# A change to a kernel

A Trainium2 kernel in Tile. Each change is traced through the code before it is run; then its result is given, and at the end why.

## The inputs

From the reference program:

~~~python
kernel_name = 'mk_decoder_postln_d1_seqx_r8_986c12'
~~~

The reference program's inputs, by name, type and shape:

~~~text
x: float32 [8, 128, 512]
ctx_4096: float32 [8, 128, 512]
mask_BxSxS2_ff0: float32 [8, 128, 128]
L0_attn_w_qkv: float32 [1536, 512]
L0_attn_b_qkv: float32 [1536]
L0_attn_w_out: float32 [512, 512]
L0_attn_b_out: float32 [512]
L0_xattn_wq: float32 [512, 4096]
L0_xattn_wk: float32 [512, 1024]
L0_xattn_wv: float32 [512, 1024]
L0_xattn_wo: float32 [4096, 512]
L0_ffn_gate_w: float32 [512, 8]
L0_ffn_up_w: float32 [512, 1024]
L0_ffn_down_w: float32 [1024, 512]
L0_ffn_fc1_w: float32 [512, 256]
L0_ffn_fc2_w: float32 [256, 512]
L0_ffn_expert_w: float32 [256, 256]
L0_ffn_ln_gamma: float32 [512]
L0_ffn_ln_beta: float32 [512]
~~~

## The kernel

This version passes the check below.

~~~python
from contextlib import ExitStack
import numpy as np
import concourse.bass as bass
import concourse.tile as tile
from concourse import mybir
from concourse._compat import with_exitstack
F32 = mybir.dt.float32
F32R = mybir.dt.float32r
BF16 = mybir.dt.bfloat16
AF = mybir.ActivationFunctionType
ALU = mybir.AluOpType
PSUM = bass.MemoryType.PSUM
DRAM = bass.MemoryType.DRAM
P = 128
B, S, D = 8, 128, 512
NT = B * S
KC = D // P
NH, HD = 32, 16
NG, GH = 8, 4
EPS = 1e-5
def bc(ap, axis, n):
    v = ap.unsqueeze(axis)
    shape = list(v.shape)
    shape[axis] = n
    return v.broadcast_to(shape)
@with_exitstack
def decoder_layer(ctx: ExitStack, tc: tile.TileContext, a, out):
    nc = tc.nc
    const = ctx.enter_context(tc.tile_pool(name="const", bufs=1))
    stage = ctx.enter_context(tc.tile_pool(name="stage", bufs=4))
    act = ctx.enter_context(tc.tile_pool(name="act", bufs=4))
    tok = ctx.enter_context(tc.tile_pool(name="tok", bufs=9))
    small = ctx.enter_context(tc.tile_pool(name="small", bufs=4))
    dram = ctx.enter_context(tc.tile_pool(name="scratch", bufs=1, space=DRAM))
    ps = ctx.enter_context(tc.tile_pool(name="ps", bufs=1, space=PSUM))
    nc.scalar.preload_act_table_set("natural_log_exp_and_others")
    eps = const.tile([P, 1], F32, name="eps")
    nc.vector.memset(eps, EPS)
    def col(name, src, n):
        t = const.tile([P, n], F32, name=name)
        nc.sync.dma_start(out=t, in_=src)
        return t
    def row(pool, name, src):
        t = pool.tile([P, D], F32, name=name)
        nc.sync.dma_start(out=t, in_=src.partition_broadcast(P))
        return t
    def f(t):
        return t.bitcast(F32)
    def split(src, hi, lo, lo_eng=None):
        nc.scalar.copy(hi, src)
        (lo_eng or nc.vector).tensor_tensor(lo, src, f(hi), ALU.subtract)
    def load_split(src, hi, lo, lo_eng=None, shape=None):
        shape = list(shape or src.shape)
        r = stage.tile([P, 512], F32, tag="raw", name="raw")
        n = 1
        for s in shape[1:]:
            n *= s
        v = r[:, :n]
        if len(shape) == 3:
            v = v.rearrange("p (a b) -> p a b", a=shape[1])
        nc.sync.dma_start(out=v, in_=src)
        split(v, hi, lo, lo_eng or nc.gpsimd)
    def mm3(po, pairs):
        n = len(pairs)
        for i, ((wh, wl), (xh, xl)) in enumerate(pairs):
            nc.tensor.matmul(po, wh, xh, start=i == 0, stop=False)
            nc.tensor.matmul(po, wh, xl, start=False, stop=False)
            nc.tensor.matmul(po, wl, xh, start=False, stop=i == n - 1)
    def psum(tag, bufs, n=512):
        return ps.tile([P, n], F32, tag=tag, bufs=bufs, name=f"ps_{tag}")
    def feature_major(src, pool, tag, bufs, halves, hf):
        hi = pool.tile([P, KC, 512], F32R, tag=tag, bufs=bufs, name="xT_h")
        lo = pool.tile([P, KC, 512], F32R, tag=tag, bufs=bufs, name="xT_l")
        for kc in range(KC):
            load_split(
                src[kc * P : (kc + 1) * P, hf * 512 : (hf + 1) * 512],
                hi[:, kc, :],
                lo[:, kc, :],
                nc.vector,
            )
        halves.append((hi, lo))
    def rstd_of(mv, name):
        v = mv[:, 1:2]
        r = small.tile([P, 1], F32, tag="rs0", name=f"{name}_r0")
        nc.scalar.activation(r, v, AF.Ln, bias=eps)
        nc.scalar.activation(r, r, AF.Exp, scale=-0.5)
        ve = small.tile([P, 1], F32, tag="rs1", name=f"{name}_ve")
        nc.vector.tensor_scalar(ve, v, EPS, -0.5, ALU.add, ALU.mult)
        t = small.tile([P, 1], F32, tag="rs2", name=f"{name}_t")
        nc.vector.tensor_scalar(t, r, r, ve, ALU.mult, ALU.mult)
        o = small.tile([P, 1], F32, tag="rs3", name=f"{name}_r")
        nc.vector.tensor_scalar(o, t, 1.5, r, ALU.add, ALU.mult)
        return o
    def moments(src, name):
        st = small.tile([P, 6], F32, tag="bst", name=f"{name}_st")
        nc.vector.bn_stats(st, src)
        mv = small.tile([P, 2], F32, tag="bmv", name=f"{name}_mv")
        nc.vector.bn_aggr(mv, st)
        return mv[:, 0:1], rstd_of(mv, name)
    def layernorm(dst, src, name):
        mean, r = moments(src, name)
        nc.vector.tensor_scalar(dst, src, mean, r, ALU.subtract, ALU.mult)
    def transpose4(src, tag, bufs):
        pt = psum(tag, bufs)
        for c in range(4):
            nc.tensor.transpose(pt[:, c * P : (c + 1) * P], src[:, c * P : (c + 1) * P], ident)
        return pt.rearrange("p (c n) -> p c n", c=4)
    def transpose_split(src, hi, lo, tag, bufs):
        split(transpose4(src, tag, bufs), hi, lo)
    zero = const.tile([P, 256], BF16, name="zero")
    nc.vector.memset(zero, 0.0)
    pz = psum("w", 1)
    for _ in range(14):
        nc.tensor.matmul(pz[:, 0:256], zero[:, 0:P], zero, start=True, stop=True)
    kscr = dram.tile([NG, 2, P, 512], F32, name="kscr")
    vscr = dram.tile([B, S, NG * P], F32, name="vscr")
    qscr = dram.tile([4, 2, 2, P, 512], F32, name="qscr")
    sscr = dram.tile([4, 2, 2, P, 512], F32, name="sscr")
    def rope(sw, pq, cos, sin, dst):
        nc.scalar.copy(sw[0:64, :], pq[64:128, :])
        nc.scalar.copy(sw[64:128, :], pq[0:64, :])
        v = lambda x: x.rearrange("p (b n) -> p b n", b=4)
        nc.vector.tensor_tensor(v(dst), v(pq), bc(cos, 1, 4), ALU.mult)
        nc.gpsimd.tensor_tensor(v(sw), v(sw), bc(sin, 1, 4), ALU.mult)
        nc.vector.tensor_tensor(dst, dst, sw, ALU.add)
    saw = tc.alloc_tile_pool(name="saw", bufs=1, side="right")
    ce = tc.alloc_tile_pool(name="ce", bufs=1)
    with tc.tile_pool(name="kv", bufs=1) as kv:
        cT, WK, WV = [], [], []
        def load_wk(g):
            wh = kv.tile([P, KC, P], F32R, tag="wk", bufs=16, name="wk_h")
            wl = kv.tile([P, KC, P], F32R, tag="wk", bufs=16, name="wk_l")
            load_split(a["wk"][:, g * P : (g + 1) * P].rearrange("(kc p) n -> p kc n", p=P), wh, wl, nc.vector)
            WK.append((wh, wl))
        def load_wv(c):
            wh = kv.tile([P, KC, 512], F32R, tag="wv", bufs=4, name="wv_h")
            wl = kv.tile([P, KC, 512], F32R, tag="wv", bufs=4, name="wv_l")
            for kc in range(KC):
                load_split(a["wv"][kc * P : (kc + 1) * P, c * 512 : (c + 1) * 512],
                           wh[:, kc, :], wl[:, kc, :], nc.vector)
            WV.append((wh, wl))
        def k_unit(hf, g):
            wh, wl = WK[g]
            pk = psum("a", 2)
            mm3(pk, [((wh[:, kc, :], wl[:, kc, :]), (cT[hf][0][:, kc, :], cT[hf][1][:, kc, :])) for kc in range(KC)])
            t = kv.tile([P, 512], F32, tag="rope_t", bufs=2, name="rope_t")
            rope(kv.tile([P, 512], F32, tag="rope_s", bufs=2, name="rope_s"), pk, cos_k, sin_k, t)
            nc.sync.dma_start(out=kscr[g, hf], in_=t)
        def v_unit(b, c):
            wh, wl = WV[c]
            xh, xl = cT[b // 4]
            sl = slice((b % 4) * P, (b % 4 + 1) * P)
            pv = psum("a", 2)
            mm3(pv, [((xh[:, kc, sl], xl[:, kc, sl]), (wh[:, kc, :], wl[:, kc, :])) for kc in range(KC)])
            vs = kv.tile([P, 512], F32, tag="vs", bufs=3, name="vs")
            nc.scalar.copy(vs, pv)
            nc.sync.dma_start(out=vscr[b, :, c * 512 : (c + 1) * 512], in_=vs)
        load_wk(0)
        feature_major(a["ctxT"], kv, "ctx", 4, cT, 0)
        load_wk(1)
        cos_k = col("cos_k", a["c_cos_k"], S)
        sin_k = col("sin_k", a["c_sin_k"], S)
        load_wv(0)
        for g in range(2, 5):
            load_wk(g)
        load_wv(1)
        for g in range(5, NG):
            load_wk(g)
        feature_major(a["ctxT"], kv, "ctx", 4, cT, 1)
        k_unit(0, 0)
        for g in range(1, NG):
            k_unit(0, g)
            v_unit((g - 1) % 4, (g - 1) // 4)
        k_unit(1, 0)
        v_unit(3, 1)
        for g in range(1, NG):
            k_unit(1, g)
            v_unit(4 + (g - 1) % 4, (g - 1) // 4)
        v_unit(7, 1)
    cos_q = col("cos_q", a["c_cos_q"], S)
    sin_q = col("sin_q", a["c_sin_q"], S)
    ident = col("ident", a["c_ident"], P)
    x1T = []
    x1 = []
    sd = tc.alloc_tile_pool(name="sd", bufs=1, side="right", reuse_waits="tile")
    sa = tc.alloc_tile_pool(name="sa", bufs=1, reuse_waits="tile")
    xT = []
    wv_h = saw.tile([P, KC, 512], F32R, tag="wbig", bufs=2, name="wv_h")
    wv_l = saw.tile([P, KC, 512], F32R, tag="wbig", bufs=2, name="wv_l")
    for kc in range(KC):
        load_split(a["wqkvT"][kc * P : (kc + 1) * P, 2 * D : 3 * D], wv_h[:, kc, :], wv_l[:, kc, :])
    feature_major(a["xT"], act, "act", 4, xT, 0)
    feature_major(a["xT"], act, "act", 4, xT, 1)
    bq = col("bqk", a["b_qkv"][0 : 2 * D].rearrange("(t p) -> p t", p=P), 8)
    bv = row(saw, "bv", a["b_qkv"][2 * D : 3 * D])
    bo = row(sd, "bo", a["b_out"])
    W = {}
    def load_wqk(t):
        W[t] = []
        for j in range(2):
            wh = saw.tile([P, KC, P], F32R, tag="wqk", bufs=4, name="wqk_h")
            wl = saw.tile([P, KC, P], F32R, tag="wqk", bufs=4, name="wqk_l")
            c0 = j * D + t * P
            load_split(a["wqkvT"][:, c0 : c0 + P].rearrange("(kc p) n -> p kc n", p=P), wh, wl)
            W[t].append((wh, wl))
    load_wqk(0)
    NK = 2
    kS = []
    for i in range(NK):
        t = sa.tile([96, 16, 2 * S], F32R, name=f"kS{i}")
        nc.gpsimd.memset(f(t), 0.0)
        kS.append(t)
    def qk_unit(t, hf, j):
        wh, wl = W[t][j]
        pq = psum("a", 2)
        mm3(pq, [((wh[:, kc, :], wl[:, kc, :]), (xT[hf][0][:, kc, :], xT[hf][1][:, kc, :])) for kc in range(KC)])
        h = sa.tile([P, 512], F32R, tag="qk", bufs=4, name="qk_h")
        l = sa.tile([P, 512], F32R, tag="qk", bufs=4, name="qk_l")
        bcol = bq[:, j * 4 + t : j * 4 + t + 1]
        nc.scalar.activation(h, pq, AF.Identity, bias=bcol)
        nc.vector.scalar_tensor_tensor(l, pq, bcol, f(h), ALU.add, ALU.subtract)
        for z, x in enumerate((h, l)):
            nc.sync.dma_start(out=(sscr if j else qscr)[t, hf, z], in_=f(x))
    for j in range(2):
        qk_unit(0, 0, j)
    VW = 32
    V = sa.tile([P, B, NH * 18 + VW - 18], F32, name="V")
    nc.gpsimd.memset(V, 1.0)
    for b in range(B):
        xh, xl = xT[b // 4]
        sl = slice((b % 4) * P, (b % 4 + 1) * P)
        pv = psum("a", 2)
        mm3(pv, [((xh[:, kc, sl], xl[:, kc, sl]), (wv_h[:, kc, :], wv_l[:, kc, :])) for kc in range(KC)])
        v3 = lambda x: x.rearrange("p (h d) -> p h d", h=NH)
        nc.vector.tensor_tensor(v3(V[:, b, 0 : NH * 18])[:, :, 0:16], v3(pv), v3(bv), ALU.add)
    for j in range(2):
        qk_unit(0, 1, j)
    O = [tok.tile([P, D], F32, tag="tok", name="O") for _ in range(B)]
    units = [(t, b) for t in range(4) for b in range(B)]
    AL, QS, KS, PR, PT, OT, OS = {}, {}, {}, {}, {}, {}, {}
    AO = psum("o", 1)
    def load_stack(k):
        t, hf = k // 2, k % 2
        if hf == 0:
            AL[t] = sa.tile([P, 8, S], F32, tag="alibi", bufs=2, name="alibi")
            nc.sync.dma_start(out=AL[t], in_=a["c_alibi"][:, t * 8 : (t + 1) * 8, :])
        qs = sa.tile([96, 4, 512], F32R, tag="qs", bufs=2, name="qs")
        for blk, z in enumerate((0, 0, 1)):
            nc.sync.dma_start(
                out=f(qs)[blk * 32 : blk * 32 + 32],
                in_=qscr[t, hf, z].rearrange("(r j) n -> r j n", j=4))
        QS[t, hf] = qs
        ks = kS[k % NK]
        for blk, z in enumerate((0, 1, 0)):
            for s in range(2):
                p0 = blk * 32 + s * 16
                nc.sync.dma_start(
                    out=f(ks)[p0 : p0 + 16, :, s * S : (s + 1) * S],
                    in_=sscr[t, hf, z, s * 64 : s * 64 + 64].rearrange("(d j) (b n) -> d (j b) n", j=4, b=4))
        KS[t, hf] = ks
    def sA(n):
        t, b = units[n]
        qs, ks, al = QS[t, b // 4], KS[t, b // 4], AL[t]
        nm = small.tile([P, 8], F32, tag="nm", name="nm")
        ns = sa.tile([P, 8, S], F32, tag="ns", bufs=2, name="ns")
        for jj in range(2):
            pS = psum("s", 2)
            for j in range(2):
                nc.tensor.matmul(
                    pS[:, j * 256 : j * 256 + 256], qs[:, jj * 2 + j, (b % 4) * S : (b % 4 + 1) * S],
                    ks[:, (jj * 2 + j) * 4 + b % 4, :], start=True, stop=True)
            for h4 in range(4):
                h = jj * 4 + h4
                nc.vector.tensor_tensor_reduce(
                    ns[:, h, :], pS[:, h4 * S : (h4 + 1) * S], al[:, h, :],
                    -0.25, 3.0e38, ALU.add, ALU.min, nm[:, h : h + 1])
            hs = slice(jj * 4, jj * 4 + 4)
            nc.gpsimd.tensor_tensor(ns[:, hs, :], ns[:, hs, :], bc(nm[:, hs], 2, S), ALU.subtract)
            nc.scalar.activation(ns[:, hs, :], ns[:, hs, :], AF.Exp, scale=-1.0)
        PR[n] = ns
    def sB(n):
        pT = sa.tile([P, 8, S], F32, tag="pT", bufs=2, name="pT")
        for j in range(2):
            sl = slice(j * 4, j * 4 + 4)
            nc.scalar.copy(pT[:, sl, :], transpose4(PR[n][:, sl, :].rearrange("p h n -> p (h n)"), "t", 2))
        PT[n] = pT
    def sC(n):
        t, b = units[n]
        pO = AO[:, 0:256]
        for z in range(2):
            for j in range(4):
                h = z * 4 + j
                c0 = (t * 8 + h) * 18
                nc.tensor.matmul(pO[32 * j : 32 * j + 32, z * S : z * S + S], V[:, b, c0 : c0 + VW], PT[n][:, h, :],
                                 start=True, stop=True)
        oS = sa.tile([P, 256], F32, tag="oS", bufs=2, name="oS")
        nc.scalar.copy(oS, pO)
        OS[n] = oS
    def sE(n):
        t, b = units[n]
        pT = AO[:, 256:512]
        for z in range(2):
            nc.tensor.transpose(pT[:, z * S : z * S + S], OS[n][:, z * S : z * S + S], ident)
        o3 = pT.rearrange("p (h d) -> p h d", d=32)
        rc = small.tile([P, 8], F32, tag="rc", name="rc")
        nc.vector.reciprocal(rc, o3[:, :, 16])
        nc.vector.tensor_tensor(
            O[b][:, t * P : (t + 1) * P].rearrange("p (h d) -> p h d", d=16), o3[:, :, 0:16], bc(rc, 2, 16), ALU.mult)
    WOUT = []
    def load_wout():
        wh = saw.tile([P, KC, 512], F32R, tag="wbig", bufs=2, name="wout_h")
        wl = saw.tile([P, KC, 512], F32R, tag="wbig", bufs=2, name="wout_l")
        for kc in range(KC):
            load_split(a["woutT"][kc * P : (kc + 1) * P, :], wh[:, kc, :], wl[:, kc, :])
        WOUT.extend((wh, wl))
    RES = {}
    def sD0(b):
        res = sd.tile([P, D], F32, tag="res", bufs=2, name="res")
        nc.sync.dma_start(out=res, in_=a["x"][b])
        nc.gpsimd.tensor_tensor(res, res, bo, ALU.add)
        RES[b] = res
    def sD1(b):
        if b % 4 == 0:
            x1T.append((act.tile([P, KC, 512], F32R, tag="act", bufs=4, name="x1T_h"),
                        act.tile([P, KC, 512], F32R, tag="act", bufs=4, name="x1T_l")))
        oh = sd.tile([P, KC, P], F32R, tag="oth", bufs=1, name="oT_h")
        ol = sd.tile([P, KC, P], F32R, tag="otl", bufs=1, name="oT_l")
        transpose_split(O[b], oh, ol, "w", 1)
        OT[b] = oh, ol
    def sD2(b):
        oh, ol = OT[b]
        wh, wl = WOUT
        res = RES[b]
        po = psum("a", 2)
        mm3(po, [((oh[:, kc, :], ol[:, kc, :]), (wh[:, kc, :], wl[:, kc, :])) for kc in range(KC)])
        nc.vector.tensor_tensor(res, po, res, ALU.add)
        xb = tok.tile([P, D], F32, tag="tok", name="x1")
        layernorm(xb, res, "ln1")
        x1.append(xb)
    def sD3(b):
        sl = slice((b % 4) * P, (b % 4 + 1) * P)
        transpose_split(x1[b], x1T[b // 4][0][:, :, sl], x1T[b // 4][1][:, :, sl], "w", 1)
    NU = len(units)
    for k in range(NK):
        load_stack(k)
    def drain(n):
        if 0 <= n - 30 < B:
            sD3(n - 30)
        if 0 <= n - 28 < B:
            sD2(n - 28)
        if 0 <= n - 27 < B:
            sD1(n - 27)
        if 0 <= n - 26 < B:
            sD0(n - 26)
    NUC = NG * B
    POOLS = {"ce": ce}
    KINDS = {
        "wq0": ("ce", 4), "wq1": ("ca", 4), "k": ("ca", 3), "v": ("ca", 6), "ns": ("ca", 3), "pt": ("ca", 4),
        "ot": ("ca", 4), "rope_s": ("ca", 2), "q": ("ca", 10), "wo0": ("ca", 8), "fy": ("ca", 4), "fz": ("ca", 2),
        "wo1": ("cb", 8), "fx": ("cb", 10),
    }
    def ct(kind, name, shape=(P, 512), dtype=F32R):
        pool, n = KINDS[kind]
        return POOLS[pool].tile(list(shape), dtype, tag=kind, bufs=n, name=name)
    WQ = {}
    flip = [0]
    def lo_engine():
        flip[0] += 1
        return nc.vector if flip[0] % 2 and flip[0] < 24 else nc.gpsimd
    def load_wq(g, h):
        kind = "wq0" if h < 2 else "wq1"
        wh, wl = ct(kind, "wq_h", (P, KC, P)), ct(kind, "wq_l", (P, KC, P))
        c0 = (g * GH + h) * P
        load_split(a["wq"][:, c0 : c0 + P].rearrange("(kc p) n -> p kc n", p=P), wh, wl, lo_engine())
        WQ[g, h] = wh, wl
    for n in range(-1, NU + 2):
        if 0 <= n < NU:
            sB(n)
        if n + 1 < NU:
            sA(n + 1)
            t, b = units[n + 1]
            if b == 0 and t < 3:
                load_wqk(t + 1)
            if b == 0 and t == 2:
                load_wout()
            k = t * 2 + b // 4 + NK
            if b % 4 == 3 and k < 8:
                load_stack(k)
        if 0 <= n - 1 < NU:
            sC(n - 1)
        if 0 <= n - 2 < NU:
            sE(n - 2)
        if 0 <= n < NU:
            t, b = units[n]
            if t < 3 and b < 4:
                qk_unit(t + 1, b // 2, b % 2)
        drain(n)
        if n in (20, 22):
            load_wq(0, (n - 20) // 2)
    sa.release()
    ca = tc.alloc_tile_pool(name="ca", bufs=1, reuse_waits="tile")
    POOLS["ca"] = ca
    WO, Q, KV = {}, {}, {}
    CP, CT, CO = {}, {}, {}
    def load_wo(g, h):
        kind = f"wo{g % 2}"
        wh, wl = ct(kind, "wo_h"), ct(kind, "wo_l")
        r0 = (g * GH + h) * P
        load_split(a["wo"][r0 : r0 + P, :], wh, wl, lo_engine())
        WO[g, h] = wh, wl
    def load_kv(u):
        g, hf = u // 2, u % 2
        k = ct("k", "k", (P, 512), F32)
        nc.sync.dma_start(out=k, in_=kscr[g, hf])
        vh = ct("v", "v_h", (P, 4, P), F32R)
        vl = ct("v", "v_l", (P, 4, P), F32R)
        load_split(vscr[hf * 4 : hf * 4 + 4, :, g * P : (g + 1) * P].rearrange("b k n -> k b n"), vh, vl)
        KV[u] = k, vh, vl
    def loads(k):
        if not 0 <= k < NUC:
            return
        u, h = k // 4, k % 4
        if u % 2 == 0:
            load_wq(u // 2, h)
            load_wo(u // 2, h)
        if h == 0:
            load_kv(u)
    def q_unit(k):
        if not 0 <= k < NUC:
            return
        u, h = k // 4, k % 4
        g, hf = u // 2, u % 2
        wh, wl = WQ[g, h]
        pq = psum("a", 2)
        mm3(pq, [((wh[:, kc, :], wl[:, kc, :]), (x1T[hf][0][:, kc, :], x1T[hf][1][:, kc, :])) for kc in range(KC)])
        Q[u, h] = ct("q", "q", dtype=F32)
        rope(ct("rope_s", "rope_s", dtype=F32), pq, cos_q, sin_q, Q[u, h])
    def cA(n):
        if not 0 <= n < NUC:
            return
        u, i = n // 4, n % 4
        b = (u % 2) * 4 + i
        k = KV[u][0]
        sl = slice(i * S, (i + 1) * S)
        mask = ca.tile([P, S], F32, tag="mask", bufs=2, name="mask")
        nc.sync.dma_start(out=mask, in_=a["mask"][b])
        nm = small.tile([P, GH], F32, tag="cnm", name="cnm")
        sm = small.tile([P, GH], F32, tag="csm", name="csm")
        ns = ct("ns", "ns", (P, GH, S), F32)
        pS = psum("s", 2)
        for h in range(GH):
            o = pS[:, h * S : (h + 1) * S]
            nc.tensor.matmul(o, Q[u, h][:, sl], k[:, sl], start=True, stop=True)
            nc.vector.tensor_tensor_reduce(
                ns[:, h, :], o, mask, -1.0, 3.0e38, ALU.add, ALU.min, nm[:, h : h + 1])
        for h in range(GH):
            nc.scalar.activation(ns[:, h, :], ns[:, h, :], AF.Exp, bias=nm[:, h : h + 1], scale=-1.0,
                                 accum_out=sm[:, h : h + 1])
        rc = small.tile([P, GH], F32, tag="crc", name="crc")
        nc.vector.reciprocal(rc, sm)
        nc.vector.tensor_tensor(ns, ns, bc(rc, 2, S), ALU.mult)
        CP[n] = ns
    def cB(n):
        if not 0 <= n < NUC:
            return
        pth = ct("pt", "pt_h", (P, GH, S), F32R)
        ptl = ct("pt", "pt_l", (P, GH, S), F32R)
        transpose_split(CP[n].rearrange("p h n -> p (h n)"), pth, ptl, "t", 2)
        CT[n] = pth, ptl
    def cC(n):
        if not 0 <= n < NUC:
            return
        u, i = n // 4, n % 4
        _, vh, vl = KV[u]
        pth, ptl = CT[n]
        pO = psum("o", 1)
        fl = lambda x: x.rearrange("p h n -> p (h n)")
        mm3(pO, [((vh[:, i, :], vl[:, i, :]), (fl(pth), fl(ptl)))])
        oh = ct("ot", "ot_h", (P, GH, S), F32R)
        ol = ct("ot", "ot_l", (P, GH, S), F32R)
        split(pO, fl(oh), fl(ol))
        CO[n] = oh, ol
    def cD(n):
        if not 0 <= n < NUC:
            return
        u, i = n // 4, n % 4
        b = (u % 2) * 4 + i
        oh, ol = CO[n]
        pw = psum("w", 1)
        mm3(pw, [((oh[:, h, :], ol[:, h, :]), WO[u // 2, h]) for h in range(GH)])
        nc.vector.tensor_tensor(x1[b], pw, x1[b], ALU.add)
    LA, LW = 6, 9
    def pair(kind, name, src, shape=(P, 512)):
        h, l = ct(kind, f"{name}_h", shape), ct(kind, f"{name}_l", shape)
        load_split(src, h, l)
        return h, l
    cols = lambda x, m: x[:, m * P : (m + 1) * P].rearrange("(kc p) n -> p kc n", p=P)
    F1, UP, DN, EF, EX, F2, AFF = [], [], [], [], [], [], []
    def ef_unit():
        eh, el = EX[0]
        for m in range(2):
            pe = psum("a", 2)
            sl = slice(m * P, (m + 1) * P)
            mm3(pe, [((eh[:, kc, sl], el[:, kc, sl]), F2[kc]) for kc in range(2)])
            h, l = ct("fx", "ef_h"), ct("fx", "ef_l")
            split(pe, h, l)
            EF.append((h, l))
    def up_load(m):
        UP.append(pair(("wq0", "wq1", "q", "q")[m // 2], "up", cols(a["up"], m), (P, KC, P)))
    def dn_load(k):
        DN.append(pair(f"wo{k // 4}", "dn", a["down"][k * P : (k + 1) * P, :]))
    def f1_load(m):
        rows = slice(m * 256, (m + 1) * 256)
        fh, fl = ct("fx", "f1_h", (P, 2, 272)), ct("fx", "f1_l", (P, 2, 256))
        load_split(a["fc1"][rows, :].rearrange("(kc p) n -> p kc n", p=P), fh[:, :, 0:256], fl)
        load_split(a["gate"][rows, :].rearrange("(kc p) n -> p kc n", p=P), fh[:, :, 256:264], fh[:, :, 264:272])
        F1.append((fh, fl))
    jobs = {
        42: [lambda: EX.append(pair("fx", "ex", a["expT"].rearrange("(kc p) n -> p kc n", p=P), (P, 2, 256)))],
        43: [lambda: F2.append(pair("fx", "f2", a["fc2"][0:P, :]))],
        44: [lambda: F2.append(pair("fx", "f2", a["fc2"][P : 2 * P, :]))],
        45: [ef_unit],
        47: [lambda: f1_load(0)],
        48: [lambda: f1_load(1)],
    }
    for m in range(4):
        jobs[51 + m] = [lambda m=m: up_load(m)]
        jobs[59 + m] = [lambda m=m: up_load(4 + m), lambda m=m: dn_load(m)]
    x2T = []
    def ln2(b):
        layernorm(x1[b], x1[b], "ln2")
        if b % 4 == 0:
            x2T.append((act.tile([P, KC, 512], F32R, tag="act", bufs=4, name="x2T_h"),
                        act.tile([P, KC, 512], F32R, tag="act", bufs=4, name="x2T_l")))
        sl = slice((b % 4) * P, (b % 4 + 1) * P)
        transpose_split(x1[b], x2T[b // 4][0][:, :, sl], x2T[b // 4][1][:, :, sl], "t", 2)
    load_wq(0, 2)
    load_kv(0)
    load_wq(0, 3)
    for n in range(NU + 2, NU + 7):
        drain(n)
        if n < NU + 6:
            q_unit(n - NU - 2)
    for h in range(2):
        load_wo(0, h)
    sd.release()
    saw.release()
    POOLS["cb"] = tc.alloc_tile_pool(name="cb", bufs=1, reuse_waits="tile")
    for h in range(2, 4):
        load_wo(0, h)
    for k in range(4, LW - 2):
        loads(k)
    for n in range(-2, NUC + 2):
        loads(n + LW)
        cA(n + 1)
        cB(n)
        cD(n - 1)
        cC(n)
        q_unit(n + LA)
        for job in jobs.get(n, []):
            job()
        if n - 2 >= NUC - 8:
            ln2(n - 2 - (NUC - 8))
    for k in range(4, 8):
        dn_load(k)
    gam = ct("fx", "gam", dtype=F32)
    nc.sync.dma_start(out=gam, in_=a["gamma"].partition_broadcast(P))
    bet = ct("fx", "bet", dtype=F32)
    nc.sync.dma_start(out=bet, in_=a["beta"].partition_broadcast(P))
    htags = ["v"] * 6 + ["pt"] * 4 + ["ot"] * 4 + ["k"] * 2
    def up_unit(hf, m):
        xh, xl = x2T[hf]
        wh, wl = UP[m]
        pu = psum("a", 2)
        mm3(pu, [((wh[:, kc, :], wl[:, kc, :]), (xh[:, kc, :], xl[:, kc, :])) for kc in range(KC)])
        r = ct("ns", "relu", (P, 512), F32)
        nc.scalar.activation(r, pu, AF.Relu)
        nc.gpsimd.tensor_tensor(r, r, r, ALU.mult)
        th, tl = htags[2 * m], htags[2 * m + 1]
        hh, hl = ct(th, "h_h"), ct(tl, "h_l")
        split(r, hh, hl)
        return hh, hl
    def lat_unit(hf, i, L):
        xh, xl = x2T[hf]
        sl = slice(i * P, (i + 1) * P)
        pl = psum("o", 1)
        for kc in range(KC):
            fh, fl = F1[kc // 2]
            j = kc % 2
            nc.tensor.matmul(pl[:, 0:272], xh[:, kc, sl], fh[:, j, :], start=kc == 0, stop=False)
            nc.tensor.matmul(pl[:, 0:264], xl[:, kc, sl], fh[:, j, 0:264], start=False, stop=False)
            nc.tensor.matmul(pl[:, 0:256], xh[:, kc, sl], fl[:, j, :], start=False, stop=kc == KC - 1)
        lg = small.tile([P, 8], F32, tag="lg", name="lg")
        nc.scalar.copy(lg, pl[:, 264:272])
        nc.vector.tensor_tensor(lg, pl[:, 256:264], lg, ALU.add)
        top = small.tile([P, 8], F32, tag="top", name="top")
        nc.vector.max(top, lg)
        rs = small.tile([P, 1], F32, tag="rsum", name="rsum")
        nc.vector.tensor_tensor(rs, top[:, 0:1], top[:, 1:2], ALU.add)
        lt = ct("fz", "lat", (P, 256), F32)
        nc.scalar.activation(lt, pl[:, 0:256], AF.Copy, scale=rs)
        pt = psum("t", 2)
        for kc in range(2):
            nc.tensor.transpose(pt[:, kc * P : (kc + 1) * P], lt[:, kc * P : (kc + 1) * P], ident)
        for kc in range(2):
            split(pt[:, kc * P : (kc + 1) * P], L[kc][0][:, sl], L[kc][1][:, sl])
    def out_unit(hf, i, H, L):
        b = hf * 4 + i
        sl = slice(i * P, (i + 1) * P)
        nc.gpsimd.tensor_tensor(x1[b], x1[b], bet, ALU.add)
        pd = psum("s", 2)
        mm3(pd, [((h[:, sl], l[:, sl]), w) for (h, l), w in zip(L + H, EF + DN)])
        mean, r = moments(pd, "ln3")
        z = ct("q", "z", dtype=F32)
        nc.vector.scalar_tensor_tensor(z, pd, mean, gam, ALU.subtract, ALU.mult)
        nc.vector.scalar_tensor_tensor(z, z, r, x1[b], ALU.mult, ALU.add)
        y = ct("rope_s", "y", (P, 512), F32)
        layernorm(y, z, "ln4")
        nc.sync.dma_start(out=out[b], in_=y)
    for hf in range(2):
        L = [(ct("fy", "lat_h"), ct("fy", "lat_l")) for _ in range(2)]
        for i in range(4):
            lat_unit(hf, i, L)
        H = [up_unit(hf, m) for m in range(8)]
        for i in range(4):
            out_unit(hf, i, H, L)
    for pool in (POOLS["cb"], ca, ce):
        pool.release()
def _consts():
    c = {}
    c["c_ident"] = np.eye(P, dtype=np.float32)
    inv = (np.float32(1.0) / np.float32(10000.0) ** (np.arange(0, P, 2, dtype=np.float32) / np.float32(P))).astype(np.float32)
    ang = np.arange(S, dtype=np.float32)[:, None] * inv[None, :]
    cos = np.concatenate([np.cos(ang), np.cos(ang)], -1).T.astype(np.float32)
    sin = np.concatenate([-np.sin(ang), np.sin(ang)], -1).T.astype(np.float32)
    sc = np.float32(1.0 / np.sqrt(np.float64(P)))
    c["c_cos_k"] = np.ascontiguousarray(cos)
    c["c_sin_k"] = np.ascontiguousarray(sin)
    c["c_cos_q"] = np.ascontiguousarray(cos * sc)
    c["c_sin_q"] = np.ascontiguousarray(sin * sc)
    m = np.arange(1, NH + 1, dtype=np.float32) * np.float32(8.0 / NH)
    slopes = (1.0 / np.power(2.0, m.astype(np.float64))).astype(np.float32)
    pos = np.arange(1 - S, 1, dtype=np.float32)
    al = (slopes[:, None] * pos[None, :]).astype(np.float32) * np.float32(4.0)
    causal = np.arange(S)[:, None] >= np.arange(S)[None, :]
    c["c_alibi"] = np.ascontiguousarray(
        np.where(causal[:, None, :], al[None, :, :], np.float32(-4.0e9)).astype(np.float32))
    return c
def kernel(x, ctx_4096, mask_BxSxS2_ff0, L0_attn_w_qkv, L0_attn_b_qkv, L0_attn_w_out, L0_attn_b_out,
           L0_xattn_wq, L0_xattn_wk, L0_xattn_wv, L0_xattn_wo, L0_ffn_gate_w, L0_ffn_up_w, L0_ffn_down_w,
           L0_ffn_fc1_w, L0_ffn_fc2_w, L0_ffn_expert_w, L0_ffn_ln_gamma, L0_ffn_ln_beta):
    import concourse.bacc as _bacc
    from concourse.bass_utils import run_bass_kernel_spmd as _run
    t = lambda v: np.ascontiguousarray(np.asarray(v).T)
    n = lambda v: np.ascontiguousarray(np.asarray(v))
    head = lambda r: r.reshape(4, 4, 2, HD).transpose(0, 2, 3, 1).reshape(-1)
    rows = np.arange(3 * D)
    order = np.concatenate([head(rows[:D]), head(rows[D : 2 * D]), rows[2 * D :]])
    arrays = {
        "x": n(x),
        "xT": t(np.asarray(x).reshape(NT, D)),
        "ctxT": t(np.asarray(ctx_4096).reshape(NT, D)),
        "mask": n(mask_BxSxS2_ff0),
        "wqkvT": t(np.asarray(L0_attn_w_qkv)[order]),
        "b_qkv": n(np.asarray(L0_attn_b_qkv)[order]),
        "woutT": t(L0_attn_w_out),
        "b_out": n(L0_attn_b_out),
        "wq": n(L0_xattn_wq),
        "wk": n(L0_xattn_wk),
        "wv": n(L0_xattn_wv),
        "wo": n(L0_xattn_wo),
        "gate": n(L0_ffn_gate_w),
        "up": n(L0_ffn_up_w),
        "down": n(L0_ffn_down_w),
        "fc1": n(L0_ffn_fc1_w),
        "fc2": n(L0_ffn_fc2_w),
        "expT": t(L0_ffn_expert_w),
        "gamma": n(L0_ffn_ln_gamma),
        "beta": n(L0_ffn_ln_beta),
    }
    arrays.update(_consts())
    nc = _bacc.Bacc("TRN2", target_bir_lowering=False, num_devices=1)
    feed, args = {}, {}
    for name, v in arrays.items():
        feed[f"in_{name}"] = v
        args[name] = nc.dram_tensor(f"in_{name}", v.shape, mybir.dt.from_np(v.dtype), kind="ExternalInput").ap()
    o = nc.dram_tensor("out_0", (B, S, D), F32, kind="ExternalOutput").ap()
    with tile.TileContext(nc, schedule_with_timeline_sim=True) as tc:
        decoder_layer(tc, args, o)
    r = _run(nc, [feed], core_ids=[0])
    return r.results[0]["out_0"]
~~~

## The check

Each version is built for the chip and then run in the instruction-level simulator with its race detector on. The run must end, and the outputs must be finite and agree with the reference within bounds. A version can fail by a data race, a semaphore race, a deadlock, NaN or inf, wrong values, a read of memory that it has not written, or a refusal by the build. The simulator fills memory that was never written with NaN and refuses most reads of bytes that still belong to an earlier tile. Tile gives a tile its slot at its first write; tiles of one tag take their slots in the order in which the code first writes them, while other ready work may be reordered; a deadlock over slots is found when the kernel is built.

## Change 1, to the kernel above

~~~diff
--- before.py
+++ after.py
@@ -226,7 +226,7 @@
     VW = 32
     V = sa.tile([P, B, NH * 18 + VW - 18], F32, name="V")
     nc.gpsimd.memset(V, 1.0)
-    for b in range(B):
+    def vs_unit(b):
         xh, xl = xT[b // 4]
         sl = slice((b % 4) * P, (b % 4 + 1) * P)
         pv = psum("a", 2)
@@ -235,15 +235,15 @@
         nc.vector.tensor_tensor(v3(V[:, b, 0 : NH * 18])[:, :, 0:16], v3(pv), v3(bv), ALU.add)
     for j in range(2):
         qk_unit(0, 1, j)
+    for b in range(4):
+        vs_unit(b)
     O = [tok.tile([P, D], F32, tag="tok", name="O") for _ in range(B)]
-    units = [(t, b) for t in range(4) for b in range(B)]
+    units = [(t, hf * 4 + i) for hf in range(2) for t in range(4) for i in range(4)]
     AL, QS, KS, PR, PT, OT, OS = {}, {}, {}, {}, {}, {}, {}
-    AO = psum("o", 1)
     def load_stack(k):
-        t, hf = k // 2, k % 2
-        if hf == 0:
-            AL[t] = sa.tile([P, 8, S], F32, tag="alibi", bufs=2, name="alibi")
-            nc.sync.dma_start(out=AL[t], in_=a["c_alibi"][:, t * 8 : (t + 1) * 8, :])
+        t, hf = k % 4, k // 4
+        AL[t, hf] = sa.tile([P, 8, S], F32, tag="alibi", bufs=2, name="alibi")
+        nc.sync.dma_start(out=AL[t, hf], in_=a["c_alibi"][:, t * 8 : (t + 1) * 8, :])
         qs = sa.tile([96, 4, 512], F32R, tag="qs", bufs=2, name="qs")
         for blk, z in enumerate((0, 0, 1)):
             nc.sync.dma_start(
@@ -260,7 +260,7 @@
         KS[t, hf] = ks
     def sA(n):
         t, b = units[n]
-        qs, ks, al = QS[t, b // 4], KS[t, b // 4], AL[t]
+        qs, ks, al = QS[t, b // 4], KS[t, b // 4], AL[t, b // 4]
         nm = small.tile([P, 8], F32, tag="nm", name="nm")
         ns = sa.tile([P, 8, S], F32, tag="ns", bufs=2, name="ns")
         for jj in range(2):
@@ -286,7 +286,7 @@
         PT[n] = pT
     def sC(n):
         t, b = units[n]
-        pO = AO[:, 0:256]
+        pO = psum("o", 1)[:, 0:256]
         for z in range(2):
             for j in range(4):
                 h = z * 4 + j
@@ -298,7 +298,7 @@
         OS[n] = oS
     def sE(n):
         t, b = units[n]
-        pT = AO[:, 256:512]
+        pT = psum("w", 1)[:, 0:256]
         for z in range(2):
             nc.tensor.transpose(pT[:, z * S : z * S + S], OS[n][:, z * S : z * S + S], ident)
         o3 = pT.rearrange("p (h d) -> p h d", d=32)
@@ -339,19 +339,13 @@
         x1.append(xb)
     def sD3(b):
         sl = slice((b % 4) * P, (b % 4 + 1) * P)
-        transpose_split(x1[b], x1T[b // 4][0][:, :, sl], x1T[b // 4][1][:, :, sl], "w", 1)
+        transpose_split(x1[b], x1T[b // 4][0][:, :, sl], x1T[b // 4][1][:, :, sl], "a", 2)
     NU = len(units)
-    for k in range(NK):
-        load_stack(k)
-    def drain(n):
-        if 0 <= n - 30 < B:
-            sD3(n - 30)
-        if 0 <= n - 28 < B:
-            sD2(n - 28)
-        if 0 <= n - 27 < B:
-            sD1(n - 27)
-        if 0 <= n - 26 < B:
-            sD0(n - 26)
+    load_stack(0)
+    def drain(n, d):
+        for lag, step in ((6, sD3), (3, sD2), (1, sD1), (0, sD0)):
+            if n - lag in d:
+                step(d[n - lag])
     NUC = NG * B
     POOLS = {"ce": ce}
     KINDS = {
@@ -373,30 +367,32 @@
         c0 = (g * GH + h) * P
         load_split(a["wq"][:, c0 : c0 + P].rearrange("(kc p) n -> p kc n", p=P), wh, wl, lo_engine())
         WQ[g, h] = wh, wl
+    D0 = {21 + 3 * b: b for b in range(4)}
     for n in range(-1, NU + 2):
         if 0 <= n < NU:
             sB(n)
         if n + 1 < NU:
             sA(n + 1)
-            t, b = units[n + 1]
-            if b == 0 and t < 3:
-                load_wqk(t + 1)
-            if b == 0 and t == 2:
+            m, i = (n + 1) // 4, (n + 1) % 4
+            if i == 0 and m < 3:
+                load_wqk(m + 1)
+            if n + 1 == 14:
                 load_wout()
-            k = t * 2 + b // 4 + NK
-            if b % 4 == 3 and k < 8:
-                load_stack(k)
         if 0 <= n - 1 < NU:
             sC(n - 1)
         if 0 <= n - 2 < NU:
             sE(n - 2)
         if 0 <= n < NU:
-            t, b = units[n]
-            if t < 3 and b < 4:
-                qk_unit(t + 1, b // 2, b % 2)
-        drain(n)
-        if n in (20, 22):
-            load_wq(0, (n - 20) // 2)
+            m, i = n // 4, n % 4
+            if m < 3:
+                qk_unit(m + 1, i // 2, i % 2)
+            if m == 3:
+                vs_unit(4 + i)
+            if i == 1 and m < 7:
+                load_stack(m + 1)
+        drain(n, D0)
+        if n in (28, 30):
+            load_wq(0, (n - 28) // 2)
     sa.release()
     ca = tc.alloc_tile_pool(name="ca", bufs=1, reuse_waits="tile")
     POOLS["ca"] = ca
@@ -537,10 +533,11 @@
     load_wq(0, 2)
     load_kv(0)
     load_wq(0, 3)
-    for n in range(NU + 2, NU + 7):
-        drain(n)
-        if n < NU + 6:
-            q_unit(n - NU - 2)
+    D1 = {b: 4 + b for b in range(4)}
+    for n in range(8):
+        drain(n, D1)
+        if n < 4:
+            q_unit(n)
     for h in range(2):
         load_wo(0, h)
     sd.release()
~~~

### Trace

1. The diff, hunk by hunk.
 - The V loop becomes `vs_unit(b)`: psum tag "a", tile V.
 - `vs_unit(0..3)` is called up front. `units` is reordered half-major. The fixed `AO` goes. `load_stack` uses `t, hf = k % 4, k // 4`, and the alibi tile is loaded for every stack.
 - sA indexes `AL[t, b // 4]`.
 - sC takes a fresh "o" psum tile, and sE takes a fresh "w" tile.
 - sD3 moves from tag "w" to "a". `drain(n, d)` uses lags 6, 3, 1, 0. Only `load_stack(0)` runs before the loop.
 - The main loop gets `D0`, new positions for `load_wqk`, `load_wout`, `qk_unit`, `vs_unit`, `load_stack`, and `load_wq` at 28 and 30.
 - The tail uses `D1` over `range(8)`, with `q_unit(n)` for n < 4.

2. Half-major units. Units 0..3 are t=0, b=0..3; unit 15 is (3, 3); unit 16 is (0, 4); unit 31 is (3, 7). Stack m covers units 4m..4m+3, with t = m % 4 and hf = m // 4, which matches `load_stack(k)`. Is each stack loaded before use? Stack 0 is loaded before the loop. Stack m+1 is loaded at n = 4m+1, and sA(4m+4) runs at n = 4m+3. Stack 7 loads at n = 25 and is first used at n = 27. This closes.

3. Are the qscr and sscr rows written before those loads? `qk_unit(m + 1, i // 2, i % 2)` at n=0 and n=1 writes t=1, hf=0, for j=0 and j=1. `load_stack(1)` follows in the body of n=1. At n=2 and n=3 the hf=1 rows are written. Stack 4 needs t=0, hf=1, written by the earlier `qk_unit(0, 1, j)`. Stack 7 needs t=3, hf=1, written at n=10 and 11. The weights W[1..3] come from `load_wqk` at n = -1, 3, 7, each before its units. This closes.

4. kS alternates two buffers. Stack 2 goes into kS[0] at n=5, while stack 0's last sA (unit 3) was issued at n=2. The zero blocks come from the memsets and no load touches them. The alibi and qs tags have two buffers each and are written in stack order. There is no cycle here.

5. V. Batches 4..7 are filled at n = 12..15. sC(16), the first unit with b=4, runs at n=17. `xT[1]` is read last at n=15, and the act slots are wanted by x1T[0] only at the first sD3. The memset of 1.0 precedes every `vs_unit`. This closes.

6. `load_wout` is issued at n=13, while wv_h and wv_l are read until `vs_unit(7)` at n=15. Could the two wbig slots deadlock? The four raw stage tiles wait for the release. `vs_unit(6)` and `vs_unit(7)` need only PE, VectorE, psum "a" and bv, with no stage tile. The next stage user is `load_wq` at n=28. No cycle forms.

7. PSUM. The "o" tile in sC is evacuated by `nc.scalar.copy(oS, pO)`. All four 32-row strips and both 128-column blocks are written, so 256 columns are covered before the read. The "w" tile in sE is written by two transposes and read by VectorE. Separate tiles mean separate banks, and Tile orders their reuse. This closes.

8. tok has nine slots. O[0..3] are first written by sE(0..3), and O[4..7] by sE(16..19) at n = 18..21. x1[0] comes from sD2(0) at n=24 and takes slot nine. x1[1] at n=27 needs O[0], whose last reader is sD1(0) at n=22. Later x1 tiles follow in the same way. O[0]'s last write is sE(12) at n=14, before the drain.

9. Does the tail's drain deadlock? In D1, sD0(6) at n=2 needs the res slot of b=4, freed by sD2(4) at n=3. sD1(5) at n=2 needs the single oth slot, also freed by sD2(4). sD2(4) depends on sD1(4), WOUT and an "a" slot, and on neither waiter. The "a" slots taken by q_unit are freed by rope, which needs neither. No cycle appears.

10. Drain trips by hand. `D0 = {21 + 3 * b: b for b in range(4)}` has keys 21, 24, 27, 30. The loop `range(-1, NU + 2)` with NU = 32 ends at n = 33.
 - sD0: 21, 24, 27, 30, all run.
 - sD1: 22, 25, 28, 31, all run.
 - sD2: 24, 27, 30, 33, all run, the last one exactly on the last trip.
 - sD3 with lag 6: 27, 30, 33, 36. The trip n = 36 does not exist.
 So sD3(3) is not called in this loop.

11. Can the tail call it? `D1 = {b: 4 + b ...}` maps keys 0..3 to batches 4..7, and `drain(n, D1)` consults D1 only. Batch 3 is absent. In the tail sD3 would fall at 6, 7, 8, 9, while `range(8)` stops at 7. So sD3(6) and sD3(7) are missed as well. These are the only two callers of drain.

12. What depends on it? sD3(b) is the sole writer of `x1T[b // 4][...][:, :, sl]`. x1T[0] gets columns 0..383 from sD3(0..2); columns 384..511 of hi and lo have no writer. x1T[1] gets only columns 0..255.

13. Who reads them? `q_unit(0)`, at n=0 of the tail, passes `x1T[hf][0][:, kc, :]` and the lo twin whole, 512 columns with hf=0. That covers columns 384..511. No later write precedes it.

14. What is in those bytes? Tag "act" has four buffers, all filled earlier by xT hi and lo for the two halves. x1T[0] takes released xT slots, so its unwritten quarter still belongs to xT tiles. The simulator refuses such a read. Finite wrong values would appear only if the stale read were allowed.

15. Weighing. Steps 2 to 9 show no build failure or race. The missing sD3 calls are certain on every schedule, because plain Python trip counts decide them. The first consumer is the matmul in q_unit(0), reading the last 128 columns of x1T[0]. The forecast is a read of bytes that still hold an earlier tile.

Verdict before the run: it reads memory that it has not written, or goes out of bounds (chance of passing: 3 in 100).

### Result

The version read memory that it had not written, or went out of bounds.

~~~text
RuntimeError: Attempt to read data for sbuf tensor x1T_h_2627 (id: 332) accessed memory that's potentially conflicting with
  - xT_l_856 (line 73, id: 116)
~~~

## Trying a fix

Step 14, resting on steps 10 to 13, predicted this: x1T_h_2627 is the refused read's tile and xT_l_856 the earlier owner of its bytes. The first patched line supplies sD3(3) before q_unit(0); the second supplies step 11's sD3(6) and sD3(7).

~~~diff
--- before.py
+++ after.py
@@ -368,5 +368,5 @@
         load_split(a["wq"][:, c0 : c0 + P].rearrange("(kc p) n -> p kc n", p=P), wh, wl, lo_engine())
         WQ[g, h] = wh, wl
-    D0 = {21 + 3 * b: b for b in range(4)}
+    D0 = {18 + 3 * b: b for b in range(4)}
     for n in range(-1, NU + 2):
         if 0 <= n < NU:
@@ -535,5 +535,5 @@
     load_wq(0, 3)
     D1 = {b: 4 + b for b in range(4)}
-    for n in range(8):
+    for n in range(10):
         drain(n, D1)
         if n < 4:
~~~

sD3(0..3) now fall at 24, 27, 30 and 33, the last trip, and sD3(4..7) at 6 to 9 of the tail. O[0] is complete at 14, before sD1(0) at 19; O[7] is first written at 21, before x1[0] in that trip. The earlier drain adds no tile but `sD3(3)`'s psum "a" tile, so a slot cycle looks unlikely. The remaining risk is a later fault that the refused read hid. Chance of passing: 88 in 100.

The patched version passed the check.

The run confirms that both edits together give passing outputs; neither was tested alone, and the patched version was not run on a chip. The patch cures the fault: all eight `sD3` calls are made, batches 0 to 3 before `q_unit(0)`. It gives up nothing of the half-major split; the first four drains start three trips earlier. `sD3(3)` on trip 33 and `sD3(7)` on tail trip 9 leave no spare trip.

## Why change 1 failed

A lagged stage runs only if its start key plus its lag is a trip of a loop that consults its table; the Python trip counts decide this, on every schedule. The passing kernel ran one counter over both loops, `range(-1, NU + 2)` and then `range(NU + 2, NU + 7)`, so work left over went on into the tail, and `sD3(7)` fell at 37. On a chip the query projection would take stale xT bytes and give wrong query columns for batches 3, 6 and 7 (not run).

The trace in hindsight. The forecast was right, with the right cause. Step 10 decided it, and step 11 closed the tail. The recounts agree: tail `sD3` trips 6 to 9 against a last trip of 7, and `sD2(3)` at 33. The slot doubts of steps 6 and 9 are settled: a program was built and ran to the refused read, and the patched version, with the first drains moved earlier, built and passed. Step 14's choice of an earlier owner was borne out by the message. No step rested on left-out lines.

To carry over. When lagged stages run from a start table in a loop, as after one continuous trip counter is split into two loops, add the largest lag to the last key of each table and compare it with that loop's last trip, then check that each call precedes the first reader of the bytes it writes.
